# A change to a kernel

A Trainium2 kernel in raw Bass. Each change is traced through the code before it is run; then its result is given, and at the end why.

## The inputs

The reference program's inputs, by name, type and shape:

~~~text
x: float32 [8, 256, 128]
ctx_1024: float32 [8, 256, 128]
mask_BxS2_ik0: int32 [8, 256]
mask_BxSxS2_fk1: float32 [8, 256, 256]
L0_attn_Wq: float32 [128, 128]
L0_attn_Wk: float32 [128, 128]
L0_attn_Wv: float32 [128, 128]
L0_attn_Wo: float32 [128, 128]
L0_xattn_Wq: float32 [128, 128]
L0_xattn_bq: float32 [128]
L0_xattn_Wk: float32 [128, 128]
L0_xattn_bk: float32 [128]
L0_xattn_Wv: float32 [128, 128]
L0_xattn_bv: float32 [128]
L0_xattn_Wo: float32 [128, 128]
L0_xattn_bo: float32 [128]
L0_ffn_w_gate: float32 [512, 128]
L0_ffn_w_up: float32 [512, 128]
L0_ffn_w_down: float32 [128, 512]
L1_attn_norm_w: float32 [4, 128]
L1_attn_norm_b: float32 [4, 128]
L1_attn_in_proj_w: float32 [4, 128, 512]
L1_attn_conv_w: float32 [4, 256, 4]
L1_attn_conv_b: float32 [4, 256]
L1_attn_xproj_w: float32 [4, 256, 96]
L1_attn_dtproj_w: float32 [4, 64, 256]
L1_attn_dtproj_b: float32 [4, 256]
L1_attn_A_log: float32 [4, 256, 16]
L1_attn_skip_D: float32 [4, 256]
L1_attn_out_proj_w: float32 [4, 256, 128]
L1_attn_fn_w: float32 [128]
L1_attn_fn_b: float32 [128]
L1_xattn_w_q: float32 [16, 128, 64]
L1_xattn_w_k: float32 [16, 128, 64]
L1_xattn_w_v: float32 [16, 128, 64]
L1_xattn_w_o: float32 [16, 64, 128]
L1_ffn_router_w: float32 [8, 128]
L1_ffn_router_b: float32 [8]
L1_ffn_expert_w: float32 [8, 128, 128]
L1_ffn_expert_b: float32 [8, 128]
~~~

## The kernel

This version passes the check below. Parts that the changes do not touch are left out, as marked.

~~~python
from contextlib import ExitStack
import concourse.bass as bass
from concourse import mybir
ALU = mybir.AluOpType
ACT = mybir.ActivationFunctionType
AX = mybir.AxisListType
F32 = mybir.dt.float32
BF16 = mybir.dt.bfloat16
I32 = mybir.dt.int32
ds = bass.ds
P = 128
B = 8
L = 256
T = B * L
NT = T // P
CH = 512
HALF = 1024
NH = 16
# ... lines 19 to 26 left out
NE = 8
class Chip:
# ... lines 29 to 32 left out
        self.made = []
    def sb(self, name, shape, dt=F32):
        return self.ctx.enter_context(self.nc.sbuf_tensor(name, shape, dt))
    def psb(self, bank):
        return self.ps[:, bank, :].bitcast(BF16)
class Stage:
    def __init__(self, chip, name):
        self.nc, self.name, self.ctx = chip.nc, name, ExitStack()
        self.whole, self.made = chip.whole, chip.made
# ... lines 42 to 46 left out
    def sb(self, name, shape, dt=F32):
        return self.ctx.enter_context(self.nc.sbuf_tensor(f"{self.name}_{name}", shape, dt))
    def sem(self, name):
        made = self.whole.enter_context(self.nc.semaphore(f"{self.name}_{name}"))
        self.made.append(made)
        return made
def constants(c):
# ... lines 54 to 61 left out
    with Stage(c, "const") as s:
        made = s.sem("made")
        with nc.Block() as block:
            @block.gpsimd
            def _(pool):
# ... lines 67 to 73 left out
                pool.affine_select(out=c.ident[:, :], in_=c.ident[:, :], compare_op=ALU.not_equal, fill=1.0,
                                   base=0, pattern=[[-1, P]], channel_multiplier=1).then_inc(made, 1)
                pool.affine_select(out=c.centre[:, :], in_=c.centre[:, :], compare_op=ALU.not_equal,
                                   fill=1.0 - 1.0 / P, base=0, pattern=[[-1, P]],
                                   channel_multiplier=1).then_inc(made, 1)
# ... lines 79 to 81 left out
def load_stage(c, g):
    nc = c.nc
    with Stage(c, "load") as s:
# ... lines 85 to 112 left out
        banks = [jobs[i:i + 4] for i in range(0, len(jobs), 4)]
        with nc.Block() as block:
# ... lines 115 to 121 left out
            def _(act):
# ... lines 123 to 129 left out
                for n in range(1, 8, 2):
                    act.wait_ge(turned, n + 1)
                    dst = c.cT if n < 4 else c.xT
                    act.activation(dst[:, (n % 4) * CH:(n % 4 + 1) * CH], c.ps[:, n % 4, :], ACT.Copy).then_inc(copied_act, 1)
# ... lines 134 to 139 left out
                for h in range(4):
                    act.wait_ge(lnv_done, h + 1)
                    act.activation(rstd[:, h * CH:(h + 1) * CH], lnv[:, h * CH:(h + 1) * CH], ACT.Exp,
                                   scale=-0.5).then_inc(rstd_done, 1)
# ... lines 144 to 188 left out
            def _(dve):
                for n in range(0, 8, 2):
                    dve.wait_ge(turned, n + 1)
                    dst = c.cT if n < 4 else c.xT
                    dve.tensor_copy(dst[:, (n % 4) * CH:(n % 4 + 1) * CH], c.ps[:, n % 4, :]).then_inc(copied_dve, 1)
                dve.wait_ge(mask_read, 16)
                dve.tensor_scalar(c.maskrow[:, :, :], mi[:, :, :], 0.0, MASKED, ALU.is_equal, ALU.mult).then_inc(mask_done, 1)
                dve.wait_ge(mask_done, 1)
                dve.tensor_reduce(c.present[:, :], c.maskrow[:, :, :], AX.X, ALU.max).then_inc(mask_done, 1)
# ... lines 198 to 200 left out
                dve.reciprocal(absent[:, :], c.present[:, :]).then_inc(mask_done, 1)
                dve.wait_ge(mask_done, 4)
                dve.tensor_tensor(c.present[:, :], c.present[:, :], absent[:, :], ALU.mult).then_inc(mask_done, 1)
                dve.wait_ge(weights_in, 16 * 13)
                for k, src in enumerate((wg[:, 0:4, :], wg[:, 4:8, :], wd[:, :])):
                    dve.tensor_reduce(part[:, k:k + 1], src, AX.XY if k < 2 else AX.X, ALU.add,
                                      apply_absolute_value=True).then_inc(sums, 1)
                for h in range(4):
                    dve.wait_ge(rstd_done, h + 1)
                    dve.tensor_tensor(c.xn[:, h * CH:(h + 1) * CH], c.ps[:, 4 + h, :], rstd[:, h * CH:(h + 1) * CH],
                                      ALU.mult).then_inc(normed, 1)
                for n in (8, 9):
                    a = n - 8
                    dve.wait_ge(turned, n + 1)
                    dve.tensor_copy(c.wqk[:, 2 * a:2 * a + 2, :], c.ps[:, n % 4, 0:2 * P]
                                    .rearrange("p (a d) -> p a d", a=2)).then_inc(step, 1)
                    dve.tensor_copy(c.wvo[:, 2 * a:2 * a + 2, :], c.ps[:, n % 4, 2 * P:4 * P]
# ... lines 218 to 225 left out
                dve.tensor_scalar(c.wmean[:, :], c.ps[:, 4, 0:3], 1.0 / (F * P), 1e-5, ALU.mult, ALU.max).then_inc(step, 1)
                dve.wait_ge(step, 3)
                dve.reciprocal(wscale[:, :], c.wmean[:, :]).then_inc(step, 1)
                dve.wait_ge(step, 4)
                for k, src in enumerate((wg[:, 0:4, :], wg[:, 4:8, :], wd[:, :])):
# ... lines 231 to 233 left out
                    dve.tensor_scalar(w, src, wscale[:, k:k + 1], ROUND, ALU.mult, ALU.add).then_inc(step, 1)
# ... lines 235 to 237 left out
                for k, dst in enumerate((wgq[:, 0:4, :], wgq[:, 4:8, :], wdq[:, :])):
# ... lines 239 to 241 left out
                    dve.tensor_scalar(dst, w, -1.0, None, ALU.max).then_inc(ternary, 1)
# ... lines 243 to 246 left out
                dve.tensor_scalar(c.bqk[:, 0:1], c.bqk[:, 0:1], 8.0 ** -0.5, None, ALU.mult).then_inc(qcopied, 1)
class Norm:
    def __init__(self, c, sq, lnv, rstd):
        self.c, self.sq, self.lnv, self.rstd = c, sq, lnv, rstd
        self.base = 4 * c.norms
        c.norms += 1
    def on_tensor(self, pe):
        c, base = self.c, self.base
        centred, squared, var_done, _, _, _, done = c.norm_sems
        for h in range(4):
            pe.matmul(c.ps[:, h, :], c.centre[:, :], c.xT[:, h * CH:(h + 1) * CH], start=True, stop=True).then_inc(centred, 1)
        for h in range(4):
            pe.wait_ge(squared, base + h + 1)
            pe.matmul(c.ps[:, 4 + h, :], c.average[:, :], self.sq[:, h * CH:(h + 1) * CH],
                      start=True, stop=True).then_inc(var_done, 1)
        pe.wait_ge(done, base + 4)
    def on_scalar(self, act):
        c, base = self.c, self.base
        centred, squared, var_done, lnv_done, rstd_done, _, _ = c.norm_sems
        for h in range(4):
            act.wait_ge(centred, base + h + 1)
            act.activation(self.sq[:, h * CH:(h + 1) * CH], c.ps[:, h, :], ACT.Square).then_inc(squared, 1)
        for h in range(4):
            act.wait_ge(var_done, base + h + 1)
            act.activation(self.lnv[:, h * CH:(h + 1) * CH], c.ps[:, 4 + h, :], ACT.Ln, bias=c.eps[:, 0:1]).then_inc(lnv_done, 1)
        for h in range(4):
            act.wait_ge(lnv_done, base + h + 1)
            act.activation(self.rstd[:, h * CH:(h + 1) * CH], self.lnv[:, h * CH:(h + 1) * CH], ACT.Exp,
                           scale=-0.5).then_inc(rstd_done, 1)
    def on_vector(self, dve):
        c, base = self.c, self.base
        _, _, _, _, rstd_done, _, done = c.norm_sems
        for h in range(4):
            dve.wait_ge(rstd_done, base + h + 1)
            dve.tensor_tensor(c.xn[:, h * CH:(h + 1) * CH], c.ps[:, h, :], self.rstd[:, h * CH:(h + 1) * CH],
                              ALU.mult).then_inc(done, 1)
        dve.wait_ge(done, base + 4)
def norm_stage(c, name, src, dst, gain=None, bias=None, add_to=None, prefetch=None, cleared=()):
    nc = c.nc
    with Stage(c, name) as s:
# ... lines 287 to 289 left out
        centred, squared, var_done, lnv_done, rstd_done, scaled, done = c.norm_sems
        base = 4 * c.norms
        c.norms += 1
        with nc.Block() as block:
            if prefetch:
                @block.sync
                def _(sp):
                    prefetch(sp)
                @block.gpsimd
                def _(pool):
                    for made in cleared:
                        pool.sem_clear(made)
            @block.tensor
            def _(pe):
                for h in range(4):
                    pe.matmul(c.ps[:, h, :], c.centre[:, :], src[:, h * CH:(h + 1) * CH],
                              start=True, stop=True).then_inc(centred, 1)
                for h in range(4):
                    pe.wait_ge(squared, base + h + 1)
                    pe.matmul(c.ps[:, 4 + h, :], c.average[:, :], sq[:, h * CH:(h + 1) * CH],
                              start=True, stop=True).then_inc(var_done, 1)
            @block.scalar
            def _(act):
                for h in range(4):
                    act.wait_ge(centred, base + h + 1)
                    act.activation(sq[:, h * CH:(h + 1) * CH], c.ps[:, h, :], ACT.Square).then_inc(squared, 1)
                for h in range(4):
                    act.wait_ge(var_done, base + h + 1)
                    act.activation(lnv[:, h * CH:(h + 1) * CH], c.ps[:, 4 + h, :], ACT.Ln,
                                   bias=c.eps[:, 0:1]).then_inc(lnv_done, 1)
                for h in range(4):
                    act.wait_ge(lnv_done, base + h + 1)
                    act.activation(rstd[:, h * CH:(h + 1) * CH], lnv[:, h * CH:(h + 1) * CH], ACT.Exp,
                                   scale=-0.5).then_inc(rstd_done, 1)
            @block.vector
            def _(dve):
                for h in range(4):
                    cols = slice(h * CH, (h + 1) * CH)
                    dve.wait_ge(rstd_done, base + h + 1)
                    if add_to is None and gain is None:
                        dve.tensor_tensor(dst[:, cols], c.ps[:, h, :], rstd[:, cols], ALU.mult).then_inc(done, 1)
                        continue
                    dve.tensor_tensor(sq[:, cols], c.ps[:, h, :], rstd[:, cols], ALU.mult).then_inc(scaled, 1)
                    dve.wait_ge(scaled, 2 * h + 1)
                    dve.tensor_scalar(lnv[:, cols], sq[:, cols], gain, bias, ALU.mult, ALU.add).then_inc(scaled, 1)
                    dve.wait_ge(scaled, 2 * h + 2)
                    dve.tensor_tensor(add_to[:, cols], add_to[:, cols], lnv[:, cols], ALU.add).then_inc(done, 1)
def linear_attention_stage(c):
    nc = c.nc
    D = P // NH
# ... lines 340 to 541 stand in the diff
    small = not masked_rows
    W = NH * D
    OG = W // P
    QB = max(1, OG // 2)
    NQK = 2 * QB
    NV = max(1, 2 * W // CH)
    NP = NQK + NV
    GRP = 4 if small else 2
    NG = NH // GRP
    NO = 1 if small else 4
    RP, RT = 8, 8
    LAG = 4
    FIRST_UNIT = NH // 2
    SCALE = float(D) ** -0.5
    O0 = 4
    WO = 5 if small else 7
    wq, wk, wv, wo = weights
    m = None if small else c.mask1
    def head(n):
        return 4 * (n % 4) + n // 4 if small else n
    with Stage(c, name) as s:
        cb = s.sb("cb", [P, L])
        q = s.sb("q", [P, 2, OG, L])
        mx = s.sb("mx", [P, 2, 2])
        den = s.sb("den", [P, RP, 2])
        rec = s.sb("rec", [P, RP, 2])
        pr = s.sb("pr", [P, RP, 2, L])
        pT = s.sb("pT", [P, RT, 2, L])
        oT = s.sb("oT", [P, OG, L])
        sm = s.sb("sm", [P, 2, 2, L])
        if masked_rows:
            k = s.sb("k", [P, 2, NH, L])
            v = s.sb("v", [P, 2, 2, W])
            neg = s.sb("neg", [P, 2, L])
        else:
            k = s.sb("k", [P, 2, L])
            v = s.sb("v", [P, 2, 2, 4, 160])
            mr = s.sb("mr", [P, 2, L])
            km = s.sb("km", [P, 2, NH, L])
            mine = s.sb("mine", [P, NH])
        (consts, ctx_in, proj, evac, neg_done, km_done, scores, s_free, shifted, max_done,
         exp_done, rec_done, pr_done, turned, pT_done, pv, oT_done, out_done, x_done) = (s.sem(n) for n in (
            "consts ctx_in proj evac neg_done km_done scores s_free shifted max_done exp_done "
            "rec_done pr_done turned pT_done pv oT_done out_done x_done").split())
        flat = pr[:, :, :, :].rearrange("p a t k -> p (a t k)")
        norm = Norm(c, flat[:, 0:T], flat[:, T:2 * T], pT[:, 0:RT // 2, :, :].rearrange("p a t q -> p (a t q)"))
        def looped(eng, body):
            body(0, 0, True, True, False)
            body(1, 1, True, False, False)
            with eng.Fori(1, B // 2 - 1) as i:
                body(i * 2, 0, False, False, False)
                body(i * 2 + 1, 1, False, False, False)
            body(B - 2, 0, False, False, False)
            body(B - 1, 1, False, False, True)
# ... lines 596 to 602 left out
        def groups(n, b, p, first):
            done = n - LAG
            if done <= 0:
                if first or done % GRP or done + NH <= 0:
                    return []
                return [((done + NH) // GRP - 1, b - 1, 1 - p, False)]
            return [(done // GRP - 1, b, p, first)] if done % GRP == 0 and done <= NH else []
        with nc.Block() as block:
            @block.gpsimd
            def _(pool):
                if small:
                    pool.memset(v[:, :, :, :], 0.0).then_inc(consts, 1)
                    pool.memset(mine[:, :], 1.0).then_inc(consts, 1)
                    pool.wait_ge(consts, 2)
                    pool.affine_select(out=mine[:, :], in_=mine[:, :], compare_op=ALU.is_ge, fill=0.0, base=0,
                                       pattern=[[-D, NH]], channel_multiplier=1).then_inc(consts, 1)
                    pool.wait_ge(consts, 3)
                    pool.affine_select(out=mine[:, :], in_=mine[:, :], compare_op=ALU.is_ge, fill=0.0, base=D - 1,
                                       pattern=[[D, NH]], channel_multiplier=-1).then_inc(consts, 1)
                else:
                    pool.memset(k[:, :, :], 0.0).then_inc(consts, 1)
                def body(b, p, fresh, first, last):
                    for n in range(NH):
                        pool.wait_ge(rec_done, b * NH + n + 1)
                        r = n % RP
                        pool.tensor_tensor(pr[:, r, :, :], pr[:, r, :, :],
                                           rec[:, r, :].unsqueeze(2).broadcast_to([P, 2, L]), ALU.mult).then_inc(pr_done, 1)
                looped(pool, body)
            @block.tensor
            def _(pe):
# ... lines 633 to 635 left out
                def project(b, n, first, second):
                    bank = c.ps[:, 6 + n % 2, :]
                    if n >= 2:
                        pe.wait_ge(evac, b * NP + n - 1)
                    elif not first:
                        pe.wait_ge(evac, b * NP)
                    if 6 + n == WO and not first and not second:
                        pe.wait_ge(x_done, b - 1)
                    if n < NQK:
                        w, src = (wq, c.xn) if n < QB else (wk, c.cT)
                        for j in range(min(2, OG)):
                            gr = 2 * (n % QB) + j
                            mm = pe.matmul(bank[:, j * L:(j + 1) * L], w[:, gr * P:(gr + 1) * P],
                                           src[:, ds(b * L, L)], start=True, stop=True)
                    else:
                        if n == NQK:
                            pe.wait_ge(ctx_in, b + 1)
                        if small:
                            for t in range(2):
                                mm = pe.matmul(bank[:, t * P:(t + 1) * P], cb[:, t * P:(t + 1) * P], wv,
                                               start=True, stop=True)
                        else:
                            t, half = divmod(n - NQK, 2)
                            mm = pe.matmul(bank, cb[:, t * P:(t + 1) * P], wv[:, half * CH:(half + 1) * CH],
                                           start=True, stop=True)
                    mm.then_inc(proj, 1)
                def score(b, p, n, first):
                    bank = c.ps[:, n % 2, :]
                    if n == 0:
                        pe.wait_ge(evac, b * NP + NQK)
                    if n >= 2 or not first:
                        pe.wait_ge(max_done if small else s_free, b * NH + n - 1)
                    h = head(n)
                    if small:
                        pe.wait_ge(km_done, b * NH + n + 1)
                    for t in range(2):
                        if small:
                            mm = pe.matmul(bank[:, t * L:(t + 1) * L], q[:, p, 0, t * P:(t + 1) * P], km[:, p, h, :],
                                           start=True, stop=True)
                        else:
                            mm = pe.matmul(bank[:, t * L:(t + 1) * L], q[:, p, h // 2, t * P:(t + 1) * P],
                                           k[:, p, h, :], start=True, stop=True)
                    mm.then_inc(scores, 1)
                def turn(b, n, first):
# ... lines 680 to 682 left out
                    for kt in range(2):
                        for t in range(2):
                            mm = pe.transpose(c.ps[:, 2 + n % 2, kt * L + t * P:kt * L + (t + 1) * P],
                                              pr[:, n % RP, t, kt * P:(kt + 1) * P], c.ident[:, :])
                    mm.then_inc(turned, 1)
                def weigh(b, p, g, first):
                    if g == 0:
                        pe.wait_ge(evac, b * NP + NP)
                        if small and not first:
                            pe.wait_ge(oT_done, b)
                    if not small and g % 2 == 0 and (g >= 4 or not first):
                        pe.wait_ge(oT_done, b * NO + g // 2 - 1)
                    pe.wait_ge(pT_done, b * NH + (g + 1) * GRP)
                    for kt in range(2):
                        for n in range(g * GRP, (g + 1) * GRP):
                            h = head(n)
                            if small:
                                i, a = h // 4, h % 4
                                mm = pe.matmul(c.ps[32 * i:32 * i + 32, O0, 0:L], v[:, p, kt, i, 32 * a:32 * a + 32],
                                               pT[:, n % RT, kt, :], start=(g == 0 and kt == 0),
                                               stop=(g == NG - 1 and kt == 1), skip_group_check=True)
                            else:
                                r = h % 2
                                at = (h // 2 % 2) * L
                                mm = pe.matmul(c.ps[64 * r:64 * r + 64, O0 + h // 4 % 2, at:at + L],
                                               v[:, p, kt, h * D:(h + 1) * D], pT[:, n % RT, kt, :],
                                               start=(kt == 0), stop=(kt == 1))
                    mm.then_inc(pv, 1)
                def out_projection(b, fresh, last):
                    pe.wait_ge(oT_done, b * NO)
                    if not fresh:
                        pe.wait_ge(x_done, b - 1)
                    if not small and not last:
                        pe.wait_ge(evac, b * NP + NP)
                    for gr in range(OG):
                        mm = pe.matmul(c.ps[:, WO, 0:L], wo[:, gr * P:(gr + 1) * P], oT[:, gr, :],
                                       start=(gr == 0), stop=(gr == OG - 1))
                    mm.then_inc(out_done, 1)
# ... lines 721 to 727 left out
                def body(b, p, fresh, first, last):
                    for n in range(NH):
                        score(b, p, n, first)
                        if not last:
                            for a in units(n):
                                project(b + 1, a, False, first)
                        if n == LAG + 3 and not first:
                            out_projection(b, fresh, False)
                        step(b, p, n, first)
# ... lines 737 to 740 left out
            def evacuate_turned(eng, b, n, first):
                eng.wait_ge(turned, b * NH + n + 1)
                if n >= RT or not first:
                    eng.wait_ge(pv, b * NG + (n - RT) // GRP + 1)
                src = c.ps[:, 2 + n % 2, :]
                dst = pT[:, n % RT, :, :].rearrange("p t q -> p (t q)")
                if small:
                    eng.tensor_copy(dst, src).then_inc(pT_done, 1)
# ... lines 749 to 751 left out
            def _(act):
                norm.on_scalar(act)
                def evacuate(b, p, n, first, second):
                    act.wait_ge(proj, b * NP + n + 1)
                    bank = c.ps[:, 6 + n % 2, :]
                    if n < NQK:
                        scale = SCALE if n < QB else 1.0
# ... lines 759 to 765 left out
                        else:
# ... lines 767 to 770 left out
                            for r in range(2) if n >= QB else ():
                                row = slice(64 * r, 64 * r + 64)
# ... lines 773 to 798 left out
                def body(b, p, fresh, first, last):
                    for n in range(NH):
                        if not last:
                            for a in units(n):
                                evacuate(b + 1, 1 - p, a, False, first)
                        if small and n + 4 < NH:
                            keys_of_head(b, p, n + 4)
                        elif small and not last:
                            if n + 4 == NH:
                                act.wait_ge(evac, b * NP + NP + NQK)
                            keys_of_head(b + 1, 1 - p, n + 4 - NH)
                        step(b, p, n, first)
                        if n >= RP or not first:
                            act.wait_ge(turned, b * NH + n - RP + 1)
                        act.wait_ge(max_done, b * NH + n + 1)
                        for t in range(2):
                            a = act.activation(pr[:, n % RP, t, :], sm[:, n % 2, t, :], ACT.Exp,
                                               bias=mx[:, n % 2, t:t + 1], scale=-1.0,
                                               accum_out=den[:, n % RP, t:t + 1])
                        a.then_inc(exp_done, 1)
                        if n == 4 and not last:
                            act.wait_ge(proj, b * NP + NP)
                            act.activation(cb[:, :], c.cT[:, ds(b * L + L, L)], ACT.Copy).then_inc(ctx_in, 1)
# ... lines 822 to 825 left out
            def _(dve):
                norm.on_vector(dve)
                def maximum(b, p, n, first):
                    dve.wait_ge(scores, b * NH + n + 1)
                    bank = c.ps[:, n % 2, :].rearrange("p (t k) -> p t k", t=2)
# ... lines 831 to 841 left out
                def invert(b, n, first):
                    dve.wait_ge(exp_done, b * NH + n + 1)
                    if n >= RP or not first:
                        dve.wait_ge(pr_done, b * NH + n - RP + 1)
                    dve.reciprocal(rec[:, n % RP, :], den[:, n % RP, :]).then_inc(rec_done, 1)
# ... lines 847 to 875 left out
                def body(b, p, fresh, first, last):
                    if masked_rows:
                        if not first:
                            dve.wait_ge(max_done, b * NH)
                        dve.tensor_scalar(neg[:, :, :], m[:, ds(b * 2, 2), :], 1.0, 1.0e8,
                                          ALU.subtract, ALU.mult).then_inc(neg_done, 1)
                        dve.wait_ge(neg_done, b + 1)
                    for n in range(NH):
                        maximum(b, p, n, first)
                        step(b, p, n, first)
                        if n == LAG + 4 and not first:
                            finish(b)
# ... lines 888 to 891 left out
def ffn_stage(c):
# ... lines 893 to 895 left out
    with Stage(c, "ffn") as s:
# ... lines 897 to 918 left out
        def looped(eng, step):
            for t in range(FIRST):
                step(t, t % 2, t)
            with eng.Fori(FIRST // 2, LAST // 2) as i:
                for p in range(2):
                    step(i * 2 + p, p, FIRST)
            for t in range(LAST, LAST + 3):
                step(t, t % 2, t)
# ... lines 927 to 1049 left out
def mamba_stage(c, g):
    nc = c.nc
    XB = RANK + 2 * NS
    QUARTERS = 4
# ... lines 1054 to 1070 left out
    with Stage(c, "ma") as s:
# ... lines 1072 to 1079 left out
        A = s.sb("A", [P, 2, 2, GQ, NO])
# ... lines 1081 to 1132 left out
        with nc.Block() as block:
# ... lines 1134 to 1190 left out
            def _(pool):
# ... lines 1192 to 1197 left out
                pool.affine_select(out=fold[:, :], in_=fold[:, :], compare_op=ALU.is_ge, fill=0.0,
                                   base=0, pattern=[[-NI, E32]], channel_multiplier=1).then_inc(consts, 1)
                pool.wait_ge(consts, 4)
                pool.affine_select(out=fold[:, :], in_=fold[:, :], compare_op=ALU.is_ge, fill=0.0,
                                   base=NI - 1, pattern=[[NI, E32]], channel_multiplier=-1).then_inc(consts, 1)
# ... lines 1203 to 1256 left out
            def _(pe):
# ... lines 1258 to 1297 left out
                def out_projection(f):
                    b = (f // QUARTERS) % 2
                    pe.wait_ge(gated, 2 * f + 2)
                    for h in range(2):
                        mm = pe.matmul(c.ps[:, PA, :], w_out[:, b, h, :], z[:, f % 3, h, :], start=(h == 0), stop=(h == 1))
                    mm.then_inc(out_ps, 1)
# ... lines 1304 to 1357 left out
            def _(act):
                def decay(k):
# ... lines 1360 to 1369 left out
                    for a in range(2):
                        no = 2 * np_ + a
                        e = act.activation(c.ps[:, 2 * (k % 2) + a, :], dtR[:, unit(f, h), q, :], ACT.Exp,
                                           scale=A[:, (f // QUARTERS) % 2, h, q, no:no + 1])
# ... lines 1374 to 1515 left out
def expert_stage(c):
    nc = c.nc
    xn = c.xn
    with Stage(c, "moe") as s:
# ... lines 1520 to 1523 left out
        before = s.sb("before", [P, NE, NE])
# ... lines 1525 to 1532 left out
        consts, logits, step, exp_done, picked, turned, pT_done, spread, masked, used, acc = (s.sem(x) for x in (
            "consts", "logits", "step", "exp_done", "picked", "turned", "pT_done", "spread", "masked", "used", "acc"))
        out_done, routed, biased = s.sem("out_done"), s.sem("routed"), s.sem("biased")
        part_1, left, part_2, part_3 = s.sem("part_1"), s.sem("left"), s.sem("part_2"), s.sem("part_3")
        NI = 2 * NE
# ... lines 1538 to 1540 left out
        with nc.Block() as block:
            @block.gpsimd
            def _(pool):
# ... lines 1544 to 1546 left out
                pool.affine_select(out=before[:, :, :], in_=before[:, :, :], compare_op=ALU.is_gt, fill=0.0, base=0,
                                   pattern=[[1, NE], [-1, NE]], channel_multiplier=0).then_inc(consts, 1)
# ... lines 1549 to 1677 left out
def decoder_kernel(nc, g):
    with ExitStack() as ctx:
        c = Chip(nc, ctx)
        c.ps = ctx.enter_context(nc.psum_tensor("ps", [P, 8, CH], F32))
        c.xT = c.sb("xT", [P, T])
        c.cT = c.sb("cT", [P, T])
        c.xn = c.sb("xn", [P, T])
        c.norm_sems = [ctx.enter_context(nc.semaphore(f"norm_{n}")) for n in ("centred", "squared", "var_done", "lnv_done", "rstd_done",
# ... lines 1686 to 1698 left out
            c.wvo = c.sb("wvo", [P, 4, P])
            c.wqk = c.sb("wqk", [P, 4, P])
# ... lines 1701 to 1718 left out
        W = NH * 64
# ... lines 1720 to 1761 left out
~~~

## The check

Each version is built for the chip and then run in the instruction-level simulator with its race detector on. The run must end, and the outputs must be finite and agree with the reference within bounds. A version can fail by a data race, a semaphore race, a deadlock, NaN or inf, wrong values, a read of memory that it has not written, or a refusal by the build. The simulator fills memory that was never written with NaN and refuses most reads of bytes that still belong to an earlier tile.

## Change 1, to the kernel above

~~~diff
--- before.py
+++ after.py
@@ -340,202 +340,237 @@
     RS = 8
     GRP = 4
     NG = NH // GRP
-    def head(n):
-        return 4 * (n % 4) + n // 4
+    NPAIR = NH // 2
     with Stage(c, "la") as s:
-        xb = s.sb("xb", [P, 2, L])
         low = s.sb("low", [P, 2 * L])
         qk = s.sb("qk", [P, 2, 2, L])
-        qm = s.sb("qm", [P, 2, NH, L])
+        qm = s.sb("qm", [P, 2, 4, L])
         cum = s.sb("cum", [P, L])
         qc = s.sb("qc", [P, L])
         rec = s.sb("rec", [P, 2, L])
         v = s.sb("v", [P, 2, 2, 4, 160])
-        sc = s.sb("sc", [P, RS, 3 * P])
-        tri = s.sb("tri", [P, 3, P])
+        sc = s.sb("sc", [P, RS, 3, P])
+        tri = s.sb("tri", [P, P])
         ones = s.sb("ones", [P, L])
-        mine = s.sb("mine", [P, NH])
+        mine = s.sb("mine", [P, 4, 4])
+        member = s.sb("member", [P, 4])
         group = s.sb("group", [P, NH, D])
         on = s.sb("on", [P, L])
-        (made, x_in, proj, v_proj, low_done, exp_done, feat, cum_done, qc_done, den_done, rec_done, v_done, qm_done,
-         scores, sc_done, pv, scaled, on_done, out_done, x_done) = (s.sem(n) for n in (
-            "made x_in proj v_proj low_done exp_done feat cum_done qc_done den_done rec_done v_done qm_done "
-            "scores sc_done pv scaled on_done out_done x_done").split())
-        def looped(eng, body):
-            body(0, 0, True, True, False)
-            body(1, 1, True, False, False)
-            with eng.Fori(1, B // 2 - 1) as i:
-                body(i * 2, 0, False, False, False)
-                body(i * 2 + 1, 1, False, False, False)
-            body(B - 2, 0, False, False, False)
-            body(B - 1, 1, False, False, True)
+        (made, proj, v_proj, low_done, exp_done, feat, cum_done, qc_done, den_done, rec_done, v_done, qm_done,
+         scores, sc_dve, sc_act, pv, scaled, on_done, out_done, x_done, member_done) = (s.sem(n) for n in (
+            "made proj v_proj low_done exp_done feat cum_done qc_done den_done rec_done v_done qm_done "
+            "scores sc_dve sc_act pv scaled on_done out_done x_done member_done").split())
+        PV, W = 6, 7
+        def tokens(b):
+            return slice(b * L, (b + 1) * L)
+        def banks(j):
+            return slice(2 * (j % 3), 2 * (j % 3) + 2)
+        def slots(j):
+            return slice(2 * (j % 4), 2 * (j % 4) + 2)
         with nc.Block() as block:
             @block.gpsimd
             def _(pool):
-                pool.memset(tri[:, :, :], 1.0).then_inc(made, 1)
+                pool.memset(tri[:, :], 1.0).then_inc(made, 1)
                 pool.memset(v[:, :, :, :, :], 0.0).then_inc(made, 1)
-                pool.memset(mine[:, :], 1.0).then_inc(made, 1)
+                pool.memset(mine[:, :, :], 1.0).then_inc(made, 1)
                 pool.memset(group[:, :, :], 1.0).then_inc(made, 1)
                 pool.memset(ones[:, :], 1.0).then_inc(made, 1)
                 pool.wait_ge(made, 5)
-                for k in (0, 2):
-                    pool.affine_select(out=tri[:, k, :], in_=tri[:, k, :], compare_op=ALU.is_ge, fill=0.0,
-                                       base=0, pattern=[[1, P]], channel_multiplier=-1).then_inc(made, 1)
-                for dst, rest in ((mine[:, :], []), (group[:, :, :], [[0, D]])):
+                pool.affine_select(out=tri[:, :], in_=tri[:, :], compare_op=ALU.is_ge, fill=0.0,
+                                   base=0, pattern=[[1, P]], channel_multiplier=-1).then_inc(made, 1)
+                for dst, pattern in ((mine[:, :, :], [[-D, 4], [-4 * D, 4]]), (group[:, :, :], [[-D, NH], [0, D]])):
                     pool.affine_select(out=dst, in_=dst, compare_op=ALU.is_ge, fill=0.0, base=0,
-                                       pattern=[[-D, NH]] + rest, channel_multiplier=1).then_inc(made, 1)
-                pool.wait_ge(made, 9)
-                for dst, rest in ((mine[:, :], []), (group[:, :, :], [[0, D]])):
+                                       pattern=pattern, channel_multiplier=1).then_inc(made, 1)
+                pool.wait_ge(made, 8)
+                for dst, pattern in ((mine[:, :, :], [[D, 4], [4 * D, 4]]), (group[:, :, :], [[D, NH], [0, D]])):
                     pool.affine_select(out=dst, in_=dst, compare_op=ALU.is_ge, fill=0.0, base=D - 1,
-                                       pattern=[[D, NH]] + rest, channel_multiplier=-1).then_inc(made, 1)
+                                       pattern=pattern, channel_multiplier=-1).then_inc(made, 1)
+                def weighted_q(b):
+                    pool.wait_ge(cum_done, b + 1)
+                    if b >= 1:
+                        pool.wait_ge(den_done, b)
+                    pool.tensor_tensor(qc[:, :], qk[:, b % 2, 0, :], cum[:, :], ALU.mult).then_inc(qc_done, 1)
+                def add_eps(b):
+                    pool.wait_ge(scaled, b + 1)
+                    pool.tensor_scalar(on[:, :], on[:, :], 1e-12, None, ALU.add).then_inc(on_done, 1)
+                weighted_q(0)
+                for b in range(B):
+                    if b >= 1:
+                        add_eps(b - 1)
+                    if b + 1 < B:
+                        weighted_q(b + 1)
+                add_eps(B - 1)
             @block.tensor
             def _(pe):
-                def project(b, p, first):
-                    pe.wait_ge(x_in, b + 1)
-                    if not first:
-                        pe.wait_ge(feat, b)
+                def project(b):
+                    if b >= 1:
                         pe.wait_ge(v_done, b)
+                        pe.wait_ge(rec_done, b)
+                    if b >= 2:
+                        pe.wait_ge(x_done, b - 1)
                     for k in range(2):
-                        mm = pe.matmul(c.ps[:, 6, k * L:(k + 1) * L], c.wqk[:, k, :], xb[:, p, :], start=True, stop=True)
+                        mm = pe.matmul(c.ps[:, W, k * L:(k + 1) * L], c.wqk[:, k, :], c.xn[:, tokens(b)], start=True, stop=True)
                     mm.then_inc(proj, 1)
+                def values_and_denominator(b):
+                    pe.wait_ge(feat, b + 1)
                     for t in range(2):
-                        mm = pe.matmul(c.ps[:, 7, t * P:(t + 1) * P], xb[:, p, t * P:(t + 1) * P], c.wvo[:, 0, :],
+                        mm = pe.matmul(c.ps[:, W, t * P:(t + 1) * P], c.xn[:, b * L + t * P:b * L + (t + 1) * P], c.wvo[:, 0, :],
                                        start=True, stop=True)
                     mm.then_inc(v_proj, 1)
-                def denominator(b, first):
                     pe.wait_ge(qc_done, b + 1)
-                    if not first:
-                        pe.wait_ge(rec_done, b)
-                    pe.matmul(c.ps[:, 4, 0:L], group[:, :, :].rearrange("p h d -> p (h d)"), qc[:, :],
+                    pe.matmul(c.ps[:, W, L:2 * L], group[:, :, :].rearrange("p h d -> p (h d)"), qc[:, :],
                               start=True, stop=True).then_inc(den_done, 1)
-                def score(b, p, n, first):
-                    h = head(n)
-                    bank = c.ps[:, n % 2, :]
-                    pe.wait_ge(qm_done, b * NH + n + 1)
-                    if n >= 2 or not first:
-                        pe.wait_ge(sc_done, b * NH + n - 1)
-                    pe.matmul(bank[:, 0:L], qk[:, p, 1, 0:P], qm[:, p, h, :], start=True, stop=True)
-                    pe.matmul(bank[:, L:L + P], qk[:, p, 1, P:L], qm[:, p, h, P:L],
-                              start=True, stop=True).then_inc(scores, 1)
-                def weigh(b, p, g, fresh):
+                def score(b, m):
+                    j = b * NPAIR + m
+                    a, p = m // 2, b % 2
+                    pe.wait_ge(qm_done, 4 * b + a + 1)
+                    if j >= 3:
+                        pe.wait_ge(sc_dve, j - 2)
+                        pe.wait_ge(sc_act, j - 2)
+                    for kt in range(2):
+                        for r in range(2):
+                            i = 2 * (m % 2) + r
+                            row = slice(32 * i, 32 * i + 32)
+                            mm = pe.matmul(c.ps[:, 2 * (j % 3) + r, 2 * kt * P:2 * P + kt * P],
+                                           qk[row, p, 1, kt * P:(kt + 1) * P], qm[row, p, a, kt * P:L], start=True, stop=True)
+                    mm.then_inc(scores, 1)
+                def weigh(b, g):
+                    p = b % 2
                     if g == 0:
                         pe.wait_ge(v_done, b + 1)
-                        if not fresh:
+                        if b >= 2:
                             pe.wait_ge(scaled, b - 1)
-                    pe.wait_ge(sc_done, b * NH + (g + 1) * GRP)
+                    pe.wait_ge(sc_dve, b * NPAIR + 2 * g + 2)
+                    pe.wait_ge(sc_act, b * NPAIR + 2 * g + 2)
                     for kt in range(2):
-                        for n in range(g * GRP, (g + 1) * GRP):
-                            h = head(n)
-                            i, a = h // 4, h % 4
-                            mm = pe.matmul(c.ps[32 * i:32 * i + 32, 2 + p, kt * P:L], v[:, p, kt, i, 32 * a:32 * a + 32],
-                                           sc[:, n % RS, 0:L] if kt == 0 else sc[:, n % RS, L:L + P],
+                        for i in range(4):
+                            n = g * GRP + i
+                            mm = pe.matmul(c.ps[32 * i:32 * i + 32, PV, p * L + kt * P:(p + 1) * L],
+                                           v[:, p, kt, i, 32 * g:32 * g + 32],
+                                           sc[:, n % RS, 0:2, :].rearrange("p a q -> p (a q)") if kt == 0 else sc[:, n % RS, 2, :],
                                            start=(g == 0 and kt == 0), stop=(g == NG - 1 and kt == 1),
                                            skip_group_check=True)
                     mm.then_inc(pv, 1)
-                def out_projection(b, fresh):
-                    pe.wait_ge(on_done, b)
-                    if not fresh:
-                        pe.wait_ge(x_done, b - 1)
-                    pe.matmul(c.ps[:, 5, 0:L], c.wvo[:, 1, :], on[:, :], start=True, stop=True).then_inc(out_done, 1)
-                pe.wait_ge(made, 11)
-                project(0, 0, True)
-                denominator(0, True)
-                def body(b, p, fresh, first, last):
-                    for n in range(NH):
-                        score(b, p, n, first)
-                        if n == 1 and not first:
-                            weigh(b - 1, 1 - p, NG - 1, True)
-                        if n == 3 and not last:
-                            project(b + 1, 1 - p, False)
-                        if n == 6 and not first:
-                            out_projection(b, fresh)
-                        if n > GRP and n % GRP == 1:
-                            weigh(b, p, n // GRP - 1, fresh)
-                        if n == 12 and not last:
-                            denominator(b + 1, False)
-                looped(pe, body)
-                weigh(B - 1, 1, NG - 1, True)
-                out_projection(B, False)
+                def out_projection(b):
+                    pe.wait_ge(on_done, b + 1)
+                    if b + 1 < B:
+                        pe.wait_ge(v_done, b + 2)
+                        pe.wait_ge(rec_done, b + 2)
+                    else:
+                        pe.wait_ge(x_done, b)
+                    pe.matmul(c.ps[:, W, 0:L], c.wvo[:, 1, :], on[:, :], start=True, stop=True).then_inc(out_done, 1)
+                pe.wait_ge(made, 10)
+                project(0)
+                values_and_denominator(0)
+                for b in range(B):
+                    for m in range(NPAIR):
+                        score(b, m)
+                        if m == 0 and b >= 1:
+                            weigh(b - 1, NG - 1)
+                        if m == 1 and b + 1 < B:
+                            project(b + 1)
+                        if m in (2, 4, 6):
+                            weigh(b, m // 2 - 1)
+                        if m == 4 and b + 1 < B:
+                            values_and_denominator(b + 1)
+                        if m == 6 and b >= 1:
+                            out_projection(b - 1)
+                weigh(B - 1, NG - 1)
+                out_projection(B - 1)
             @block.scalar
             def _(act):
-                def copy_x(b, p, fresh):
-                    if not fresh:
-                        act.wait_ge(v_proj, b - 1)
-                    act.activation(xb[:, p, :], c.xn[:, ds(b * L, L)], ACT.Copy).then_inc(x_in, 1)
-                def prepare(b, p, fresh):
+                def exponentials(b):
                     act.wait_ge(proj, b + 1)
-                    act.activation(low[:, :], c.ps[:, 6, :], ACT.Relu, scale=-1.0).then_inc(low_done, 1)
+                    if b >= 1:
+                        act.wait_ge(feat, b)
+                    act.activation(low[:, :], c.ps[:, W, :], ACT.Relu, scale=-1.0).then_inc(low_done, 1)
                     act.wait_ge(low_done, b + 1)
                     act.activation(low[:, :], low[:, :], ACT.Exp, scale=-1.0).then_inc(exp_done, 1)
+                def values(b):
                     act.wait_ge(v_proj, b + 1)
-                    if not fresh:
-                        act.wait_ge(pv, b * NG - NG)
-                    act.activation(v[:, p, :, :, :].rearrange("p t i (a c) -> p (t i) a c", c=40)[:, :, :, 0:D],
-                                   c.ps[:, 7, 0:L].rearrange("p (i a d) -> p i a d", a=4, d=D), ACT.Copy).then_inc(v_done, 1)
+                    if b >= 2:
+                        act.wait_ge(pv, (b - 1) * NG)
+                    act.activation(v[:, b % 2, :, :, :].rearrange("p t i (a c) -> p (t i) a c", c=40)[:, :, :, 0:D],
+                                   c.ps[:, W, 0:L].rearrange("p (i a d) -> p i a d", a=4, d=D), ACT.Copy).then_inc(v_done, 1)
+                def own_rows(b, a):
                     act.wait_ge(feat, b + 1)
-                    if not fresh:
-                        act.wait_ge(scores, b * NH - NH)
-                    for n in range(NH):
-                        h = head(n)
-                        act.activation(qm[:, p, h, :], qk[:, p, 0, :], ACT.Copy, scale=mine[:, h:h + 1]).then_inc(qm_done, 1)
-                act.wait_ge(made, 11)
-                copy_x(0, 0, True)
-                copy_x(1, 1, True)
-                prepare(0, 0, True)
-                prepare(1, 1, True)
-                copy_x(2, 0, False)
-                prepare(2, 0, False)
-                copy_x(3, 1, False)
-                with act.Fori(1, B // 2 - 1) as i:
-                    for p in range(2):
-                        prepare(i * 2 + p + 1, 1 - p, False)
-                        copy_x(i * 2 + p + 2, p, False)
-                prepare(B - 1, 1, False)
+                    if b >= 2:
+                        act.wait_ge(scores, (b - 1) * NPAIR)
+                    act.activation(qm[:, b % 2, a, :], qk[:, b % 2, 0, :], ACT.Copy, scale=member[:, a:a + 1]).then_inc(qm_done, 1)
+                def keep_full(b, m):
+                    j = b * NPAIR + m
+                    act.wait_ge(scores, j + 1)
+                    if j >= 4:
+                        act.wait_ge(pv, (j - 4) // 2 + 1)
+                    act.activation(sc[:, slots(j), 1, :], c.ps[:, banks(j), P:2 * P], ACT.Copy).then_inc(sc_act, 1)
+                exponentials(0)
+                act.wait_ge(member_done, 1)
+                act.wait_ge(made, 10)
+                for a in range(4):
+                    own_rows(0, a)
+                values(0)
+                for b in range(B):
+                    for m in range(NPAIR):
+                        keep_full(b, m)
+                        if b + 1 < B:
+                            if m == 1:
+                                exponentials(b + 1)
+                            if m >= 4:
+                                own_rows(b + 1, m - 4)
+                            if m == 4:
+                                values(b + 1)
             @block.vector
             def _(dve):
-                def features(b, p):
+                def features(b):
+                    p = b % 2
                     dve.wait_ge(exp_done, b + 1)
-                    dve.scalar_tensor_tensor(out=qk[:, p, :, :].rearrange("p a l -> p (a l)"), in0=c.ps[:, 6, :],
+                    if b >= 2:
+                        dve.wait_ge(scores, (b - 1) * NPAIR)
+                        dve.wait_ge(qc_done, b - 1)
+                        dve.wait_ge(qm_done, 4 * (b - 1))
+                    dve.scalar_tensor_tensor(out=qk[:, p, :, :].rearrange("p a l -> p (a l)"), in0=c.ps[:, W, :],
                                              scalar=0.0, in1=low[:, :], op0=ALU.max, op1=ALU.add).then_inc(feat, 1)
                     dve.wait_ge(feat, b + 1)
+                    if b >= 1:
+                        dve.wait_ge(qc_done, b)
                     dve.tensor_tensor_scan(cum[:, :], ones[:, :], qk[:, p, 1, :], 0.0, ALU.mult, ALU.add).then_inc(cum_done, 1)
-                    dve.wait_ge(cum_done, b + 1)
-                    dve.tensor_tensor(qc[:, :], qk[:, p, 0, :], cum[:, :], ALU.mult).then_inc(qc_done, 1)
-                def invert(b, p):
+                def invert(b):
                     dve.wait_ge(den_done, b + 1)
-                    dve.reciprocal(rec[:, p, :], c.ps[:, 4, 0:L]).then_inc(rec_done, 1)
-                def keep_causal(b, n, first):
-                    dve.wait_ge(scores, b * NH + n + 1)
-                    if n >= RS or not first:
-                        dve.wait_ge(pv, b * NG + (n - RS) // GRP + 1)
-                    dve.tensor_tensor(sc[:, n % RS, :], c.ps[:, n % 2, 0:3 * P], tri[:, :, :].rearrange("p a q -> p (a q)"),
-                                      ALU.mult).then_inc(sc_done, 1)
-                def divide(b, p):
+                    dve.reciprocal(rec[:, b % 2, :], c.ps[:, W, L:2 * L]).then_inc(rec_done, 1)
+                def keep_causal(b, m):
+                    j = b * NPAIR + m
+                    dve.wait_ge(scores, j + 1)
+                    if j >= 4:
+                        dve.wait_ge(pv, (j - 4) // 2 + 1)
+                    dve.tensor_tensor(sc[:, slots(j), 0:3:2, :],
+                                      c.ps[:, banks(j), 0:3 * P].rearrange("p r (a q) -> p r a q", a=3)[:, :, 0:3:2, :],
+                                      tri[:, :].unsqueeze(1).unsqueeze(1).broadcast_to([P, 2, 2, P]), ALU.mult).then_inc(sc_dve, 1)
+                def divide(b):
+                    p = b % 2
                     dve.wait_ge(pv, b * NG + NG)
                     dve.wait_ge(rec_done, b + 1)
-                    dve.tensor_tensor(on[:, :], c.ps[:, 2 + p, 0:L], rec[:, p, :], ALU.mult).then_inc(scaled, 1)
-                    dve.wait_ge(scaled, b + 1)
-                    dve.tensor_scalar(on[:, :], on[:, :], 1e-12, None, ALU.add).then_inc(on_done, 1)
+                    if b >= 1:
+                        dve.wait_ge(out_done, b)
+                    dve.tensor_tensor(on[:, :], c.ps[:, PV, p * L:(p + 1) * L], rec[:, p, :], ALU.mult).then_inc(scaled, 1)
                 def finish(b):
                     dve.wait_ge(out_done, b + 1)
-                    dve.tensor_tensor(c.xT[:, ds(b * L, L)], c.xT[:, ds(b * L, L)], c.ps[:, 5, 0:L],
-                                      ALU.add).then_inc(x_done, 1)
-                dve.wait_ge(made, 11)
-                features(0, 0)
-                invert(0, 0)
-                def body(b, p, fresh, first, last):
-                    for n in range(NH):
-                        keep_causal(b, n, first)
-                        if n == 2 and not first:
-                            divide(b - 1, 1 - p)
-                        if n == 7 and not first:
+                    dve.tensor_tensor(c.xT[:, tokens(b)], c.xT[:, tokens(b)], c.ps[:, W, 0:L], ALU.add).then_inc(x_done, 1)
+                dve.wait_ge(made, 10)
+                dve.tensor_reduce(member[:, :], mine[:, :, :], AX.X, ALU.add).then_inc(member_done, 1)
+                features(0)
+                invert(0)
+                for b in range(B):
+                    for m in range(NPAIR):
+                        keep_causal(b, m)
+                        if m == 2 and b >= 1:
+                            divide(b - 1)
+                        if m == 2 and b + 1 < B:
+                            features(b + 1)
+                        if m == 5 and b + 1 < B:
+                            invert(b + 1)
+                        if m == 7 and b >= 1:
                             finish(b - 1)
-                        if n == 8 and not last:
-                            features(b + 1, 1 - p)
-                        if n == 13 and not last:
-                            invert(b + 1, 1 - p)
-                looped(dve, body)
-                divide(B - 1, 1)
+                divide(B - 1)
                 finish(B - 1)
 def cross_attention_stage(c, name, D, masked_rows, weights):
     nc = c.nc
~~~

### Trace

1. Hunks in order.
 - Buffers: `xb` and semaphores `x_in`, `sc_done` go. `qm` shrinks to 4 slices, `tri` to [P, P], `mine` becomes [P, 4, 4]. `member`, `sc_dve`, `sc_act`, `member_done` are new.
 - PSUM: scores use banks 0 to 5 by `banks(j)`, `PV` = 6 holds both parities, `W` = 7 holds projections, values, denominator and output projection.
 - gpsimd: masks (made up to 10), then `weighted_q` and `add_eps`.
 - PE: 32-row score matmuls in pairs, new `weigh`, new waits in `project` and `out_projection`.
 - ACT: `exponentials`, `values`, `own_rows`, `keep_full`.
 - DVE: `features`, `invert`, `keep_causal` on two thirds of the columns, `divide`, `finish`. Loops are unrolled over b.

2. Mask values. The memsets give made = 5. One select on `tri` and two for `mine`, `group` give 8, and two more give 10, matching `wait_ge(made, 10)`. With D = 8, `mine[p, a, i]` is 1 for p in [8a+32i, 8a+32i+8). The reduction over i gives `member[p, a]` = 1 when (p//8)%4 = a. Inside rows 32i to 32i+31 that leaves head 4i+a. The old order, h = 4*(n%4)+n//4, has i = n%4 and a = n//4. The new pair m has i = 2*(m%2)+r and a = m//2, the same mapping. Closed.

3. Score shapes. kt = 0 writes columns 0:256 from `qm[row, p, a, 0:256]`. kt = 1 writes 256:384 from 128 columns. The K = 32 operands both start at 32i, which the Trainium skill's tensor-engine page allows as row tiles. Could two row tiles write one bank together? r = 0 and r = 1 use different banks, the next pair uses the next two, and bank reuse at j = 3 waits for `sc_dve` and `sc_act` at j-2 = 1, meaning pair 0 has been read. Closed.

4. SBUF score slots. Pair j takes slots 2*(j%4) and the next. At j = 4 both readers' waits ask pv ≥ 1, which `weigh(0, 0)` supplies after score m = 2. At j = 8 they ask pv ≥ 3, from `weigh(0, 2)` at m = 6. At j = 10 they ask 4, from `weigh(0, 3)` at b = 1, m = 0. Counts agree with placement.

5. Startup. PE: `project(0)` gives proj = 1. ACT `exponentials(0)` gives exp_done = 1. DVE `features(0)` gives feat = 1, cum_done = 1. Pool `weighted_q(0)` gives qc_done = 1. PE then posts v_proj = 1, den_done = 1, DVE `invert(0)` posts rec_done = 1, and ACT `values(0)` posts v_done = 1. No cycle.

6. Trip b = 0. After `score(0, 1)`, `project(1)` waits v_done ≥ 1 and rec_done ≥ 1, both met; b = 1 skips the x_done wait. ACT runs `exponentials(1)` after `keep_full(0, 1)`. DVE runs `features(1)` after `keep_causal(0, 2)`. PE at m = 4 waits feat ≥ 2 and qc_done ≥ 2; `weighted_q(1)` needs den_done ≥ 1, met. `values(1)` gives v_done = 2, and `invert(1)` at m = 5 gives rec_done = 2. At m = 6, `if m == 6 and b >= 1` is false, so no output projection is issued. Trip 0 ends with out_done = 0 and x_done = 0.

7. Trip b = 1, PE order: `score(1, 0)`, `weigh(0, 3)`, `score(1, 1)`, then `project(2)`. The last has `if b >= 2: pe.wait_ge(x_done, b - 1)`, so it waits x_done ≥ 1. Who supplies that 1? Only `finish`, with `dve.wait_ge(out_done, b + 1)` first. `finish(0)` therefore needs out_done ≥ 1. Only `out_projection` increments out_done, and `out_projection(0)` is on PE at `if m == 6 and b >= 1` of this same trip, behind the stopped `project(2)`. The DVE also reaches `finish(0)` only at m = 7, after `keep_causal(1, 7)` has waited scores ≥ 16, while PE has posted 10.

8. Could anything break the cycle? x_done comes from `s.sem` of this stage and the printed stage increments it nowhere but in `finish`. If x_done starts at zero, as every first-trip count here assumes, the waits are: PE at x_done ≥ 1 with value 0; DVE runs `keep_causal(1, 0)` and `(1, 1)` and then waits scores ≥ 11 with value 10; ACT passes `keep_full(1, 1)` and stops in `exponentials(2)` at proj ≥ 3 with value 2; Pool stops in `add_eps(0)` at scaled ≥ 1, because `divide(0)` sits behind `keep_causal(1, 2)`. All four compute queues are stopped whatever the timing. The count that matches the placement is b-2, since `project(b)` sits in trip b-1 before the output projection of b-2.

9. Neighbouring count. `out_projection(0)` asks v_done ≥ 2 and rec_done ≥ 2, yet `values_and_denominator(2)` is issued at m = 4 of that trip and needs 3 of rec_done. Its write of bank 7, columns 0:L, could meet DVE's `invert(2)`, which reads the denominator of batch 2 at L:2L of that bank. That would be a bank collision, but it lies after the stop in step 7.

10. Bank sharing before the stop. `keep_full` and `keep_causal` read disjoint columns of the same bank, both released by `scores`. ACT `values(0)` may read bank 7 columns 0:L while PE writes the denominator at L:2L with `start=True`. The Trainium skill's PSUM page says two engines on one bank and quadrant collide on silicon, even with disjoint columns and even for two reads. It does not say that the simulator reports this. A report here would precede the hang. `weigh(1, 0)` against `divide(0)` in bank 6 has the same form but lies past the stop.

11. Remaining reuse. `cum` is rewritten after `dve.wait_ge(qc_done, b)`, `qc` after den_done, and `on` after out_done. `qk` parity reuse waits scores, qc_done and qm_done. These close.

12. Forecast. The certain fault is the circular wait in trip b = 1: `project(2)` needs x_done ≥ 1, which needs a matmul queued later on the same PE queue. The only competitor for first place is a bank-conflict report on banks 0 to 5 or 7 during trip 0. The hang is independent of schedule and ranks first.

Verdict before the run: it deadlocks (chance of passing: 2 in 100).

### Result

The version failed with a data race.

~~~text
PsumBankConflict: PSUM bank conflict (core 0): PE WRITE(ps) and the earlier Activation READ(ps) both use PSUM bank 7, partitions 0-31, and nothing orders them: the earlier instruction is Activation instruction #35 and engine PE is only synchronized with Activation instructions through #30.
Prior Instruction I-1275 : ACT Activation wait:S[la_v_proj]>=1 out=[dt.float32@la_v_set:[[2560, 128], [40, 32], [1, 8]]] in=[dt.float32@ps_set+3584:[[4096, 128], [1, 256]], 0, 1, 0] func=ActivationFunctionType.Copy  update:S[la_v_done]++1
Current Instruction I-381 :  PE Matmult wait:S[la_qc_done]>=1 out=[dt.float32@ps_set+3840:[[4096, 128], [1, 256]]] in=[dt.float32@la_qc_set:[[256, 128], [1, 256]], dt.float32@la_group_set:[[128, 128], [1, 128]]] start_tensor_calc=True stop_tensor_calc=True tile_size=(128, 128) tile_position=(0, 0)  update:S[la_den_done]++1
~~~

## Trying a fix

Step 10 found it: ACT #35 is `values(0)` reading bank 7; the PE write is the denominator, lacking `v_done`. The same slip lies in `out_projection` (step 9), bank 6's `scaled` count and the paired score readers. Step 7's `x_done` count is mended too. Each needs its preceding reader's count.

~~~diff
--- before.py
+++ after.py
@@ -407,6 +407,6 @@
                         pe.wait_ge(v_done, b)
                         pe.wait_ge(rec_done, b)
-                    if b >= 2:
-                        pe.wait_ge(x_done, b - 1)
+                    if b >= 3:
+                        pe.wait_ge(x_done, b - 2)
                     for k in range(2):
                         mm = pe.matmul(c.ps[:, W, k * L:(k + 1) * L], c.wqk[:, k, :], c.xn[:, tokens(b)], start=True, stop=True)
@@ -418,4 +418,5 @@
                                        start=True, stop=True)
                     mm.then_inc(v_proj, 1)
+                    pe.wait_ge(v_done, b + 1)
                     pe.wait_ge(qc_done, b + 1)
                     pe.matmul(c.ps[:, W, L:2 * L], group[:, :, :].rearrange("p h d -> p (h d)"), qc[:, :],
@@ -439,6 +440,6 @@
                     if g == 0:
                         pe.wait_ge(v_done, b + 1)
-                        if b >= 2:
-                            pe.wait_ge(scaled, b - 1)
+                        if b >= 1:
+                            pe.wait_ge(scaled, b)
                     pe.wait_ge(sc_dve, b * NPAIR + 2 * g + 2)
                     pe.wait_ge(sc_act, b * NPAIR + 2 * g + 2)
@@ -454,7 +455,7 @@
                 def out_projection(b):
                     pe.wait_ge(on_done, b + 1)
-                    if b + 1 < B:
-                        pe.wait_ge(v_done, b + 2)
-                        pe.wait_ge(rec_done, b + 2)
+                    if b + 2 < B:
+                        pe.wait_ge(v_done, b + 3)
+                        pe.wait_ge(rec_done, b + 3)
                     else:
                         pe.wait_ge(x_done, b)
@@ -501,4 +502,5 @@
                     j = b * NPAIR + m
                     act.wait_ge(scores, j + 1)
+                    act.wait_ge(sc_dve, j + 1)
                     if j >= 4:
                         act.wait_ge(pv, (j - 4) // 2 + 1)
~~~

Bank 7 now passes through each writer and reader in turn, bank 6 waits for `divide`, and ACT reads each score pair after DVE. The new waits could close a cycle, but every count is supplied earlier: `values(b + 1)` needs only pair 4, and `divide(b - 1)` only pair 2. The last two output projections wait for `x_done`. A value error hidden behind the first fault remains the main risk. Chance of passing: 83 in 100.

The patched version passed the check.

The pass confirms that the denominator's wait removes the reported conflict and that the corrected counts let all trips end; it was not run on a chip. The patch cures. It gives up ACT and DVE reading one score pair together, and `weigh` overlapping `divide`. No hunk was tested alone, so whether the simulator reports two readers stays open. "Only pair 4" and "only pair 2" are false: `values` also waits `v_proj`, `divide` also waits `pv`.

## Why change 1 failed

The rule is per bank and 32-partition quadrant, as the Trainium skill's PSUM page states; disjoint columns do not help. Before the change the denominator had bank 4 and the values bank 7, so the two never met. `pe.wait_ge(v_done, b + 1)` is a cure because `v_done` is posted by the reading instruction. A chip would be harmed if the two overlapped, since the skill gives error 1004 and wrong read data even at disjoint columns.

The trace in hindsight. Step 12 went wrong. It put the hang first because it "is independent of schedule", though step 10 had the exact pair: "ACT `values(0)` may read bank 7 columns 0:L while PE writes the denominator at L:2L". Step 10 left open whether the simulator reports it, although the check runs with a race detector on. The pair sits in the prologue, long before `project(2)`. Step 5's "No cycle" looked only at progress.

Step 3 rightly closed its own question, two row tiles writing one bank, but not the pair that step 10 set out: ACT and DVE read one score bank unordered, and the PSUM page counts reads against reads. The patched version orders them with `act.wait_ge(sc_dve, j + 1)`.

The hang of steps 7 and 8 recounts correctly, but the conflict ended the run before it; the patched version waits `x_done` ≥ b - 2 from b = 3. Step 9's short counts become b + 3 where b + 2 < B, and the last two output projections wait for `x_done` ≥ b. The bank 6 pair is ordered by `pe.wait_ge(scaled, b)`. The patched version has none of these faults.

To carry over. When a change alters which engines use a PSUM bank, list each engine's reads and writes per bank and quadrant, ignoring columns, and find the chain of semaphore waits that orders each pair of accesses by two different engines, from the prologue on. An unordered pair met there outranks a deadlock in a later trip.
